# Reordering of start-up work around the first expert block: last fold item, first gathers and transposes, warm-up matmuls, and an adapter gather

A Trainium2 kernel in raw Bass, reviewed for correctness before it was run.

## The reference

~~~python
import numpy as np
import jax
import jax.numpy as jnp
def _softmax(x, axis=-1):
    return jax.nn.softmax(x, axis=axis)
def _gelu(x):
    return jax.nn.gelu(x, approximate=True)
def _silu(x):
    return jax.nn.silu(x)
def _sigmoid(x):
    return jax.nn.sigmoid(x)
def _layernorm(x, axis=-1, eps=1e-05):
    m = jnp.mean(x, axis=axis, keepdims=True)
    v = jnp.var(x, axis=axis, keepdims=True)
    return (x - m) / jnp.sqrt(v + eps)
def _scatter_add(tgt, idx, src, axis=0):
    return tgt.at[idx].add(src)
def _segment_sum(src, seg, n):
    return jax.ops.segment_sum(src, seg, n)
kernel_name = 'mk_adaln_ffn_d2_seqx_r8_36c87a'
def setup_inputs(seed: int=0):
    np.random.seed(seed)
    _w = jnp.asarray
    def _rec_inputs():
        import jax
        import jax.numpy as jnp
        _rk = jax.random.key(seed)
        x = -7.109e-05 + 0.9999 * jax.random.normal(jax.random.fold_in(_rk, 1), (128, 32, 256), jnp.float32)
        _lenS = 32 - jax.random.randint(jax.random.fold_in(_rk, 7), (128,), 0, max(1, 32 // 4) + 1, jnp.int32)
        _lenS2 = 32 - jax.random.randint(jax.random.fold_in(_rk, 8), (128,), 0, max(1, 32 // 4) + 1, jnp.int32)
        itok_B_0_7 = jax.random.randint(jax.random.fold_in(_rk, 11), (128,), 0, 8, jnp.int32)
        return (x, itok_B_0_7)
    x, itok_B_0_7 = _rec_inputs()
    def _L0_cond_setup():
        import jax, jax.numpy as jnp
        import numpy as np
        B, C, D, T, N_SUBJECTS = (128, 32, 32, 256, 8)
        key = jax.random.key(seed)
        kx, ks, kw = jax.random.split(key, 3)
        x = jax.random.normal(kx, (B, C, T), dtype=jnp.float32)
        subjects = jax.random.randint(ks, (B,), 0, N_SUBJECTS, dtype=jnp.int64)
        weights = jax.random.normal(kw, (N_SUBJECTS, C, D), dtype=jnp.float32) * (1.0 / C ** 0.5)
        return {'x': x, 'subjects': subjects, 'weights': weights}
    _L0_cond_all = _L0_cond_setup()
    _L0_cond_in = {k: v for k, v in _L0_cond_all.items() if k in ('weights',)}
    del _L0_cond_all
    def _L0_ffn_setup():
        import jax, jax.numpy as jnp
        import numpy as np
        B, T, D, E, H = (4, 256, 256, 4, 1024)
        TOPK = 2
        CAPACITY_FACTOR = 1
        key = jax.random.key(seed)
        k0, k1, k2, k3 = jax.random.split(key, 4)
        x = jax.random.normal(k0, (B, T, D), dtype=jnp.float32)
        Wg = jax.random.normal(k1, (D, E), dtype=jnp.float32) * 0.02
        bg = jnp.zeros((E,), dtype=jnp.float32)
        W1 = jax.random.normal(k2, (E, D, H), dtype=jnp.float32) * (1.0 / np.sqrt(D))
        W2 = jax.random.normal(k3, (E, H, D), dtype=jnp.float32) * (1.0 / np.sqrt(H))
        return {'x': x, 'Wg': Wg, 'bg': bg, 'W1': W1, 'W2': W2}
    _L0_ffn_all = _L0_ffn_setup()
    _L0_ffn_in = {k: v for k, v in _L0_ffn_all.items() if k in ('Wg', 'bg', 'W1', 'W2')}
    del _L0_ffn_all
    def _L1_cond_setup():
        import jax, jax.numpy as jnp
        import numpy as np
        def _lora_linear(x, W, A, B, adapter_indices):
            base = jnp.einsum('bsd,df->bsf', x, W)
            Ai = A[adapter_indices]
            Bi = B[adapter_indices]
            lora = jnp.einsum('bsr,brf->bsf', jnp.einsum('bsd,bdr->bsr', x, Ai), Bi)
            return base + lora
        key = jax.random.key(seed)
        ks = jax.random.split(key, 10)
        H, I, N, R = (256, 1024, 8, 16)
        B, S = (4, 256)
        std_h = 1.0 / np.sqrt(H)
        std_i = 1.0 / np.sqrt(I)
        x = jax.random.normal(ks[0], (B, S, H), dtype=jnp.float32)
        adapter_indices = jax.random.randint(ks[1], (B,), 0, N, dtype=jnp.int32)
        Wg = jax.random.normal(ks[2], (H, I), dtype=jnp.float32) * std_h
        Wu = jax.random.normal(ks[3], (H, I), dtype=jnp.float32) * std_h
        Wd = jax.random.normal(ks[4], (I, H), dtype=jnp.float32) * std_i
        Ag = jax.random.normal(ks[5], (N, H, R), dtype=jnp.float32) * std_h
        Bg = jnp.zeros((N, R, I), dtype=jnp.float32) + 0.01
        Au = jax.random.normal(ks[6], (N, H, R), dtype=jnp.float32) * std_h
        Bu = jnp.zeros((N, R, I), dtype=jnp.float32) + 0.01
        Ad = jax.random.normal(ks[7], (N, I, R), dtype=jnp.float32) * std_i
        Bd = jnp.zeros((N, R, H), dtype=jnp.float32) + 0.01
        return {'x': x, 'Wg': Wg, 'Wu': Wu, 'Wd': Wd, 'Ag': Ag, 'Bg': Bg, 'Au': Au, 'Bu': Bu, 'Ad': Ad, 'Bd': Bd, 'adapter_indices': adapter_indices}
    _L1_cond_all = _L1_cond_setup()
    _L1_cond_in = {k: v for k, v in _L1_cond_all.items() if k in ('Wg', 'Wu', 'Wd', 'Ag', 'Bg', 'Au', 'Bu', 'Ad', 'Bd')}
    del _L1_cond_all
    def _L1_ffn_setup():
        import jax, jax.numpy as jnp
        import numpy as np
        key = jax.random.key(seed)
        k1, k2, k3, k4 = jax.random.split(key, 4)
        B, S, D_IN, D_OUT = (4, 512, 256, 256)
        x = jax.random.normal(k1, (B, S, D_IN), dtype=jnp.float32)
        weight = jax.random.normal(k2, (D_OUT, D_IN), dtype=jnp.float32) * 0.02
        scale_weight = jax.random.uniform(k3, (D_OUT,), dtype=jnp.float32, minval=0.5, maxval=1.5)
        bias = jax.random.normal(k4, (D_OUT,), dtype=jnp.float32) * 0.02
        return {'x': x, 'weight': weight, 'scale_weight': scale_weight, 'bias': bias}
    _L1_ffn_all = _L1_ffn_setup()
    _L1_ffn_in = {k: v for k, v in _L1_ffn_all.items() if k in ('weight', 'scale_weight', 'bias')}
    del _L1_ffn_all
    return {'x': x, 'itok_B_0_7': itok_B_0_7, 'L0_cond_weights': _L0_cond_in['weights'], 'L0_ffn_Wg': _L0_ffn_in['Wg'], 'L0_ffn_bg': _L0_ffn_in['bg'], 'L0_ffn_W1': _L0_ffn_in['W1'], 'L0_ffn_W2': _L0_ffn_in['W2'], 'L1_cond_Wg': _L1_cond_in['Wg'], 'L1_cond_Wu': _L1_cond_in['Wu'], 'L1_cond_Wd': _L1_cond_in['Wd'], 'L1_cond_Ag': _L1_cond_in['Ag'], 'L1_cond_Bg': _L1_cond_in['Bg'], 'L1_cond_Au': _L1_cond_in['Au'], 'L1_cond_Bu': _L1_cond_in['Bu'], 'L1_cond_Ad': _L1_cond_in['Ad'], 'L1_cond_Bd': _L1_cond_in['Bd'], 'L1_ffn_weight': _L1_ffn_in['weight'], 'L1_ffn_scale_weight': _L1_ffn_in['scale_weight'], 'L1_ffn_bias': _L1_ffn_in['bias']}
def reference(x, itok_B_0_7, L0_cond_weights, L0_ffn_Wg, L0_ffn_bg, L0_ffn_W1, L0_ffn_W2, L1_cond_Wg, L1_cond_Wu, L1_cond_Wd, L1_cond_Ag, L1_cond_Bg, L1_cond_Au, L1_cond_Bu, L1_cond_Ad, L1_cond_Bd, L1_ffn_weight, L1_ffn_scale_weight, L1_ffn_bias):
    import jax
    import jax.numpy as jnp
    def _L0_cond_ref(x, subjects, weights):
        import jax, jax.numpy as jnp
        import numpy as np
        B, C, D, T, N_SUBJECTS = (128, 32, 32, 256, 8)
        w = weights[subjects]
        out = jnp.einsum('bct,bcd->bdt', x, w)
        return out
    def _L0_ffn_ref(x, Wg, bg, W1, W2):
        import jax, jax.numpy as jnp
        import numpy as np
        B, T, D, E, H = (4, 256, 256, 4, 1024)
        TOPK = 2
        CAPACITY_FACTOR = 1
        Bq, Tq, Dq = x.shape
        N = Bq * Tq
        capacity = int(N * CAPACITY_FACTOR / E)
        flat_x = x.reshape(N, Dq)
        logits = flat_x @ Wg + bg
        top_vals, top_idx = jax.lax.top_k(logits, TOPK)
        sparse = jnp.full_like(logits, -jnp.inf)
        sparse = sparse.at[jnp.arange(N)[:, None], top_idx].set(top_vals)
        probs = jax.nn.softmax(sparse, axis=-1)
        out = jnp.zeros_like(flat_x)
        for i in range(E):
            assigned = (top_idx == i).any(axis=-1)
            score = jnp.where(assigned, probs[:, i], -jnp.inf)
            sel_p, sel_idx = jax.lax.top_k(score, capacity)
            p = jnp.where(jnp.isfinite(sel_p), sel_p, 0.0)[:, None]
            tok = flat_x[sel_idx]
            h = jax.nn.gelu(tok @ W1[i], approximate=False)
            y = h @ W2[i] * p
            out = out.at[sel_idx].add(y)
        return out.reshape(Bq, Tq, Dq)
    def _L1_cond_ref(x, Wg, Wu, Wd, Ag, Bg, Au, Bu, Ad, Bd, adapter_indices):
        import jax, jax.numpy as jnp
        import numpy as np
        def _lora_linear(x, W, A, B, adapter_indices):
            base = jnp.einsum('bsd,df->bsf', x, W)
            Ai = A[adapter_indices]
            Bi = B[adapter_indices]
            lora = jnp.einsum('bsr,brf->bsf', jnp.einsum('bsd,bdr->bsr', x, Ai), Bi)
            return base + lora
        gate = _lora_linear(x, Wg, Ag, Bg, adapter_indices)
        up = _lora_linear(x, Wu, Au, Bu, adapter_indices)
        h = jax.nn.silu(gate) * up
        return _lora_linear(h, Wd, Ad, Bd, adapter_indices)
    def _L1_ffn_ref(x, weight, scale_weight, bias):
        import jax, jax.numpy as jnp
        import numpy as np
        w = weight * scale_weight[:, None]
        out = jnp.einsum('bsi,oi->bso', x, w) + bias
        return out
    x = x + _L0_ffn_ref(_L0_cond_ref(x, itok_B_0_7, L0_cond_weights), L0_ffn_Wg, L0_ffn_bg, L0_ffn_W1, L0_ffn_W2)
    x = x + _L1_ffn_ref(_L1_cond_ref(x, L1_cond_Wg, L1_cond_Wu, L1_cond_Wd, L1_cond_Ag, L1_cond_Bg, L1_cond_Au, L1_cond_Bu, L1_cond_Ad, L1_cond_Bd, itok_B_0_7), L1_ffn_weight, L1_ffn_scale_weight, L1_ffn_bias)
    return x
_drawn_inputs = setup_inputs
def setup_inputs(seed=0):
    import zlib
    import numpy as np
    out = dict(_drawn_inputs(seed))
    spreads = {'L0_ffn_bg': (0.0, 0.1),
     'L1_cond_Bg': (0.009999999776482582, 0.6),
     'L1_cond_Bu': (0.009999999776482582, 0.6),
     'L1_cond_Bd': (0.009999999776482582, 0.6)}
    factors = {'L1_cond_Ag': 6.321, 'L1_cond_Au': 6.276, 'L1_cond_Ad': 6.232, 'L1_ffn_bias': 3.367}
    for name, (base, spread) in spreads.items():
        noise = np.random.default_rng([zlib.crc32(name.encode()), seed]).standard_normal(out[name].shape)
        drawn = base * np.exp(spread * noise) if base else spread * noise
        out[name] = jnp.asarray(drawn.astype(out[name].dtype))
    for name, factor in factors.items():
        out[name] = (out[name] * factor).astype(out[name].dtype)
    return out
~~~

## The kernel before

This version passed the check below.

Parts that the change does not touch are left out, as marked.

~~~python
import concourse.bass as bass
from concourse import mybir
from contextlib import ExitStack
import numpy as np
P = 128
TOK, D, HID = 4096, 256, 1024
G = TOK // P
E, CAP = 4, 1024
EH = E // 2
Q = CAP // P
R2, Q2 = P // 2, 2 * CAP // P
KD, KH = D // P, HID // P
BT = 512
GB = BT // P
NB0, NB1 = E * CAP // BT, TOK // BT
NAD = 8
C = 2
SB = BT // 32
MAGIC = 12582912.0
LOG2E, LN2_HI, LN2_LO = 1.4426950408889634, 0.693145751953125, 1.4286068203094173e-06
EXP_C = [1 / 5040, 1 / 720, 1 / 120, 1 / 24, 1 / 6, 0.5, 1.0]
SEARCH_STEPS, SEARCH_BITS = 10, 3
HIGH_STEPS, LOW_BITS = 5, 15
CAND = 2 ** SEARCH_BITS - 1
SUMS = 4
RANK = 16
PAIR = 2
ROWB = 2 * HID
ROWP = D + E
DEAD = 65536.0
PLAN_BYTES = 9856
F_COLS = {"ident": P, "adapter": NAD, "gate_w": KD * 32, "subj_w": NAD * 32}
F2_COLS = {"cols": 11, "iota": P, "before": P, "restart": 2 * E * G, "behind": E * G, "gate_b": E,
           "scale": D, "out_bias": KD, "steps": HIGH_STEPS * CAND}
I_COLS = {"subj": G, "sample": TOK // 32}
# ... lines 36 to 52 left out
def adaln_moe_lora(nc, A, outT):
    f32, f32r, bf16 = mybir.dt.float32, mybir.dt.float32r, mybir.dt.bfloat16
    i32, u32, i16 = mybir.dt.int32, mybir.dt.uint32, mybir.dt.int16
    ALU, ACT, AX = mybir.AluOpType, mybir.ActivationFunctionType, mybir.AxisListType
    flat_rows = nc.dram_tensor("flat_rows", (TOK + P, ROWP), f32).ap()
    x1_rows = nc.dram_tensor("x1_rows", (TOK + P, D), f32).ap()
    b_rows = nc.dram_tensor("b_rows", (2 * P, ROWB), f32).ap()
    bd_rows = nc.dram_tensor("bd_rows", (2 * P, D), f32).ap()
    ctx = ExitStack()
    with ctx:
# ... lines 63 to 72 left out
        def sem(name):
            return ctx.enter_context(nc.semaphore(name))
# ... lines 75 to 129 left out
        cursor[0] = work_at
        w1, w2 = two("w1", [P, KD, HID]), two("w2", [P, KH, D])
        w1_raw, w2_raw = sb("w1_raw", [P, KD, HID], f32), sb("w2_raw", [P, KH, D], f32)
        pos_r, pos_q = sb("pos_r", [P, E, G, C], bf16), sb("pos_q", [P, E, G, C], bf16)
# ... lines 134 to 155 left out
        XT_PARTS = [(0, 1024), (1024, 1024), (2048, 1024), (3072, BT), (3584, BT)]
# ... lines 157 to 232 left out
        bank = [ctx.enter_context(nc.psum_tensor(f"bank{i}", [P, BT], f32)) for i in range(8)]
# ... lines 234 to 243 left out
        raw1_in, raw2_in = sem("raw1_in"), sem("raw2_in")
        flat_out = sem("flat_out")
        x1_init, spare_out = sem("x1_init"), sem("spare_out")
        zeroed = sem("zeroed")
        z_mm, z_ev, z_tr, z_in, blocks_in = sem("z_mm"), sem("z_ev"), sem("z_tr"), sem("z_in"), sem("blocks_in")
        mix_rows, mixed = sem("mix_rows"), sem("mixed")
        prob_in, rows_in, slot_in = sem("prob_in"), sem("rows_in"), sem("slot_in")
        logit_mm = sem("logit_mm")
        fold_in, item_mm, item_ev = sem("fold_in"), sem("item_mm"), sem("item_ev")
        ident_in = sem("ident_in")
        hi0, lo0 = sem("hi0"), sem("lo0")
# ... lines 255 to 281 left out
        def pieces(t):
            n = max(1, 1024 // t.shape[2])
            return [slice(a, min(a + n, t.shape[1])) for a in range(0, t.shape[1], n)]
        def halves(raw, hi, lo, k, n=BT):
            return [(raw[:, k, i:i + n], hi[:, k, i:i + n], lo[:, k, i:i + n]) for i in range(0, lo.shape[2], n)]
        def rows_of(raw, hi, lo, n):
            return [(raw[:, i:i + n, :], hi[:, i:i + n, :], lo[:, i:i + n, :]) for i in range(0, lo.shape[1], n)]
        SPLITS1 = [*(p for r, w in ((wg_raw, wg), (wu_raw, wu)) for k in range(KD) for p in halves(r, *w, k)),
                   *rows_of(a_raw[:, 0:KD, :], *ag, KD), *rows_of(a_raw[:, KD:2 * KD, :], *au, KD),
                   *halves(b_raw[:, :, 0:HID], *bg, 0), *halves(b_raw[:, :, HID:2 * HID], *bu, 0),
                   *rows_of(raw_wd, *wd, 2), *rows_of(raw_bd, *bd, 1)]
        SPLIT_STEPS = [*range(13, 17), *range(21, 25), 29, 30, 31, *range(32, 38), 42, 43]
        assert len(SPLITS1) == len(SPLIT_STEPS)
        ITEMS = G + KH // 2 + 1
        ROWS_FIRST = 12
        ROW_STEPS = [2] * SEARCH_STEPS
        assert ROWS_FIRST + sum(ROW_STEPS) == G and len(ROW_STEPS) == SEARCH_STEPS
        LAST0 = KH * NB0
        STEPS0 = LAST0 + 2 * KH
        MAKE_STEPS = (6, 8, 10, 12)
        def step0(s):
            b = min(max(s // KH - 1, 0), NB0 - 1)
            part = int(KH <= s < 2 * KH or s >= LAST0 + KH)
            n = BT // 2 if b in (0, NB0 - 1) else BT
            return b, s % KH, part, slice(part * n, (part + 1) * n), slice(0, n)
        PLAN_STEPS = [*range(5 * KH + 2, 6 * KH + 2), *range(7 * KH, 8 * KH)]
        WAIT_ROWS, FOLDS_FIRST = 2, 2
        FIRST_BANKS = (6, 7, 4, 5)
        LO_W1, LO_ALL = 2 * KD, 2 * KD + 2
        def parts_before(b):
            return GB + KD * (b - 1) if b else 0
        out_v = outT.rearrange("k p (s n) -> p k s n", n=32)
        def last_stores(queue, side):
            t, n = NB1 - 1, SB // 4
            mine = [[(2 * j + side) * n + i for i in range(n)] for j in range(2)]
            to = [[queue.value_load(sample_at[0:1, t * SB + i:t * SB + i + 1], min_val=0, max_val=TOK // 32 - 1) for i in half]
                  for half in mine]
            for j in range(2):
                queue.wait_ge(out_ev, KD * (NB1 + j))
                for i, s_ in zip(mine[j], to[j]):
                    queue.dma_start(out_v[:, :, bass.ds(s_, 1), :], out_sb[1][:, :, i * 32:(i + 1) * 32].unsqueeze(2)
                                    ).then_inc(out_done[1], 16)
        block = ctx.enter_context(nc.Block())
        @block.sync
        def _(sp):
            xT_v = A["xT"].rearrange("(k p) n -> p k n", p=P)
            x_v = A["x"].rearrange("(g p) d -> p g d", p=P)
            sp.dma_start(pack_i[:, :], A["pack_i"]).then_inc(pack_in, 16)
            sp.dma_start(pack_f[:, :], A["pack_f"]).then_inc(pack_in, 16)
            for i, (at_, n) in enumerate(XT_PARTS):
                sp.dma_start(xT[i][:, :, :], xT_v[:, :, at_:at_ + n]).then_inc(xT_in[i], 16)
            sp.dma_start(pack_f2[:, :], A["pack_f2"]).then_inc(pack2_in, 16)
            sp.wait_ge(xT_in[2], 16)
            for i in range(8):
                sp.dma_start(x_sb[:, i * GB:(i + 1) * GB, 0:D], x_v[:, i * GB:(i + 1) * GB, :]).then_inc(x_in[i], 16)
            sp.wait_ge(x_in[5], 16)
            def load_w1(e):
# ... lines 339 to 346 left out
            for rows, n in ((x1_rows, D), (flat_rows, ROWP)):
                sp.dma_start(rows[TOK:TOK + P, :], zeros[:, 0:n]).then_inc(spare_out, 16)
            wg_v = A["L1_cond_Wg"].rearrange("(k p) n -> p k n", p=P)
            flat_v = flat_rows[0:TOK].rearrange("(p g) d -> p g d", g=G)
            for i in range(8):
                if i == ROWS_FIRST // GB:
                    sp.wait_ge(flat_out, 16 * i)
                sp.wait_ge(rows_in, i + 1)
                sp.dma_start(flat_v[:, i * GB:(i + 1) * GB, :], x_sb[:, i * GB:(i + 1) * GB, :]).then_inc(flat_out, 16)
                if i == ROWS_FIRST // GB - 1:
                    sp.wait_ge(raw0_in, 16)
# ... lines 358 to 382 left out
                sp.wait_ge(w1_new, KH * (e - 1))
                sp.wait_ge(w2_new, KH * (e - 1))
                load_w1(e)
                load_w2(e)
            sp.wait_ge(lo1, len(SPLITS1))
            for i, part in enumerate(b_all):
                sp.dma_start(b_rows[i * P:(i + 1) * P, :], part[:, 0, 0:ROWB].bitcast(f32)).then_inc(b_out, 16)
                sp.dma_start(bd_rows[i * P:(i + 1) * P, :], part[:, 0, ROWB:].bitcast(f32)).then_inc(b_out, 16)
            for t in range(NB1 - 1):
                sp.wait_ge(out_ev, KD * (t + 1))
                for i in range(SB):
                    s_ = sp.value_load(sample_at[0:1, t * SB + i:t * SB + i + 1], min_val=0, max_val=TOK // 32 - 1)
                    sp.dma_start(out_v[:, :, bass.ds(s_, 1), :], out_sb[t % 2][:, :, i * 32:(i + 1) * 32].unsqueeze(2)
                                 ).then_inc(out_done[t % 2], 16)
            last_stores(sp, 0)
            sp.wait_ge(out_done[0], 16 * SB * NB1 // 2)
            sp.wait_ge(out_done[1], 16 * SB * NB1 // 2)
        @block.gpsimd
        def _(pool):
            pool.memset(zeros[:, :], 0.0).then_inc(zeroed, 1)
            pool.memset(subj_block[:, :, :], 0.0).then_inc(zeroed, 1)
            pool.memset(mix[:, :, :], 0.0).then_inc(zeroed, 1)
            pool.wait_ge(zeroed, 3)
            pool.wait_ge(mix_rows, 1)
            pool.tensor_copy(mix[96:128, :, 96:128], mix_row[96:128, :, :]).then_inc(mixed, 1)
            def gather(b):
                e, half = b // 2, b % 2
                pool.wait_ge(route_out, e + 1)
                if b:
                    pool.wait_ge(xsT, parts_before(b))
                    pool.wait_ge(slot_in, b)
                for q in range(GB):
                    pool.indirect_dma_start(
                        out=xg[:, q, :], out_offset=None, in_=flat_rows[:, :],
                        in_offset=bass.IndirectOffsetOnAxis(ap=slot_row[:, e, half * GB + q:half * GB + q + 1], axis=0),
                    ).then_inc(gathered[q], 16)
            def scatter(b):
                e, half = b // 2, b % 2
                if b:
                    pool.wait_ge(scattered, 16 * GB * b)
                for q in range(GB):
                    pool.wait_ge(y_out, GB * b + q + 1)
                    pool.indirect_dma_start(
                        out=x1_rows[:, :],
                        out_offset=bass.IndirectOffsetOnAxis(ap=slot_row[:, e, half * GB + q:half * GB + q + 1], axis=0),
                        in_=y_sb[half][:, q, :], in_offset=None, compute_op=ALU.add).then_inc(scattered, 16)
            pool.wait_ge(mixed, 4)
            pool.wait_ge(fold_w_in, 48)
            pool.tensor_tensor(wfT_s[:, :, :], wfT[:, :, :], wf_scale.unsqueeze(1).to_broadcast([P, KD, D]),
                               ALU.mult).then_inc(fold_in, 1)
            pool.wait_ge(flat_out, 128)
            pool.wait_ge(spare_out, 32)
            gather(0)
            for b in range(NB0):
                if b + 1 < NB0:
                    gather(b + 1)
                if b == 2:
                    pool.wait_ge(x1_init, 64)
                    scatter(0)
                if b >= 2:
                    scatter(b - 1)
            def gather_b(t):
                if t >= 2:
                    pool.wait_ge(acc1, t - 1)
                pool.indirect_dma_start(
                    out=b_pair[t % 2][:, :].bitcast(f32), out_offset=None, in_=b_rows[:, :],
                    in_offset=bass.IndirectOffsetOnAxis(ap=b_row[:, t:t + 1], axis=0)).then_inc(b_in[t % 2], 16)
            def gather_bd(t):
                if t >= 2:
                    pool.wait_ge(acc1, t - 1)
                for i in range(2 if t == NB1 - 1 else 1):
                    pool.indirect_dma_start(
                        out=bd_pair[t % 2][:, i, :].bitcast(f32), out_offset=None, in_=bd_rows[:, :],
                        in_offset=bass.IndirectOffsetOnAxis(ap=bd_row[:, i, t:t + 1], axis=0)).then_inc(bd_in[t % 2], 16)
            def gather_x1(t):
                if t >= 2:
                    pool.wait_ge(x1_t, KD * (t - 1))
                for q in range(GB):
                    pool.indirect_dma_start(
                        out=x1_sb[t % 2][:, q, :], out_offset=None, in_=x1_rows[:, :],
                        in_offset=bass.IndirectOffsetOnAxis(ap=x1_row[:, t * GB + q:t * GB + q + 1], axis=0),
                    ).then_inc(x1_in[t % 2], 16)
            pool.wait_ge(b_out, 64)
            pool.wait_ge(packed_in, 1)
            for t in range(2):
                gather_b(t)
            pool.wait_ge(ids_in, 4)
            pool.wait_ge(xsT, parts_before(NB0))
            pool.wait_ge(slot_in, NB0)
            pool.wait_ge(scattered, 16 * GB * (NB0 - 1))
            for q in range(GB):
                pool.indirect_dma_start(
                    out=x1_first[:, q, :], out_offset=None, in_=x1_rows[:, :],
                    in_offset=bass.IndirectOffsetOnAxis(ap=x1_row[:, q:q + 1], axis=0)).then_inc(first_in, 16)
            pool.wait_ge(first_in, 16 * GB)
            scatter(NB0 - 1)
            pool.wait_ge(scattered, 16 * GB * NB0)
            gather_x1(1)
            for t in range(2):
                gather_bd(t)
            for t in range(2, NB1):
                gather_x1(t)
                gather_b(t)
                gather_bd(t)
        @block.scalar
        def _(act):
            act.wait_ge(pack_in, 32)
            act.activation(ident_r[:, :], ident, ACT.Copy).then_inc(ident_in, 1)
            act.wait_ge(zeroed, 2)
            for j in range(4):
                r = slice(32 * j, 32 * j + 32)
                last = act.activation(subj_block[r, :, r], subj_w[r, :, :], ACT.Copy)
            last.then_inc(blocks_in, 1)
            for q in range(4):
                act.wait_ge(z_mm, q + 1)
                act.activation(zT[:, q, :], bank[q][:, 0:2 * P], ACT.Copy).then_inc(z_ev, 1)
            act.wait_ge(mix_rows, 1)
            act.wait_ge(zeroed, 3)
            for j in range(3):
                r = slice(32 * j, 32 * j + 32)
                act.activation(mix[r, :, r], mix_row[r, :, :], ACT.Copy).then_inc(mixed, 1)
            act.wait_ge(pack2_in, 16)
            act.activation(vals[:, :, 0], cols[:, 0:1].to_broadcast([P, G]), ACT.Copy)
            act.activation(vals[:, :, 1], iota[:, 1:G + 1], ACT.Copy).then_inc(vals_in, 1)
            for n in range(ITEMS - 1):
                act.wait_ge(item_mm, n + 1)
                src = bank[n % 4]
                if n < G:
                    last = act.activation(x_sb[:, n, 0:D], src[:, 0:D], ACT.Copy)
                else:
                    last = act.activation(raw_wd[:, 2 * (n - G):2 * (n - G) + 2, :],
                                          src[:, :].rearrange("p (a n) -> p a n", a=2), ACT.Copy)
                last.then_inc(item_ev, 1)
                if n < G and n % GB == GB - 1 and n >= ROWS_FIRST - 1:
                    if n == ROWS_FIRST - 1:
# ... lines 518 to 521 left out
                if n in (ROWS_FIRST + 3, ROWS_FIRST + 5):
                    k = (n - ROWS_FIRST - 3) // 2
                    if k == 0:
                        act.wait_ge(raw0_in, 16)
                    act.activation(w1[0][:, k, :], w1_raw[:, k, :], ACT.Copy).then_inc(hi0, 1)
                if n == G - 1:
                    act.wait_ge(raw0_in, 32)
                    for a in pieces(w2_raw):
                        act.activation(w2[0][:, a, :], w2_raw[:, a, :], ACT.Copy).then_inc(hi0, 1)
                    act.activation(warm[:, :], cols[:, 0:1], ACT.Gelu)
            def first_hi(c):
                act.wait_ge(xsT, c + 1)
                act.activation(xs[0][0][:, :, c * P:(c + 1) * P],
# ... lines 535 to 540 left out
            def slot_scales(b):
                act.activation(slot_p[:, b // 2, b % 2 * GB:(b % 2 + 1) * GB], xg[:, :, D + b // 2], ACT.Copy).then_inc(slot_in, 1)
            def rows_of_y(b, quarters):
                e = b // 2
                if b >= 2 and quarters[0] == 0:
                    act.wait_ge(scattered, 16 * GB * (b - 1))
                for q in quarters:
                    if b == NB0 - 1 and q >= 2:
                        act.wait_ge(down0, STEPS0 - GB + q + 2)
                    elif q == 0:
                        act.wait_ge(down0, KH * (b + 2))
                    act.activation(y_sb[b % 2][:, q, :], y_at(b, q), ACT.Copy,
                                   scale=slot_p[:, e, (b % 2) * GB + q:(b % 2) * GB + q + 1]).then_inc(y_out, 1)
            def last_hi(q):
                if q >= 2:
                    act.wait_ge(down0, STEPS0 - GB + q + 2)
                elif q == 0:
                    act.wait_ge(down0, KH * (NB0 + 1))
                act.activation(y_last[0][:, q, :], y_at(NB0 - 1, q), ACT.Copy,
                               scale=slot_p[:, E - 1, GB + q:GB + q + 1]).then_inc(y_hi, 1)
            def adapter_column(t, par, i):
                at_ = act.value_load(pair_at[0:1, bass.ds(2 * t + i, 1)], min_val=0, max_val=P - RANK)
                r = slice(i * RANK, (i + 1) * RANK)
                for j in range(2):
                    act.activation(a_pair[par][:, 0:KD, 2 * j:2 * j + 2, r],
                                   a_all[j][:, 0:2 * KD, bass.ds(at_, RANK)].bitcast(f32).rearrange("p (i k) r -> p k i r", i=2),
                                   ACT.Copy)
                return act.activation(ad_pair[par][:, :, r], a_raw[:, 2 * KD:, bass.ds(at_, RANK)], ACT.Copy)
            first_hi(0)
            act.wait_ge(item_mm, ITEMS)
            act.activation(raw_bd[:, 0, :], bank[(ITEMS - 1) % 4][:, 0:D], ACT.Copy).then_inc(item_ev, 1)
            first_hi(1)
            for s in range(STEPS0):
                b, h, part, _, n = step0(s)
                act.wait_ge(up0, s + 1)
                if s >= 4:
                    act.wait_ge(down0, s - 3)
                act.activation(hid[s % 4][0][:, n], bank[s % 2][:, n], ACT.Gelu)
                if s >= 2:
                    act.wait_ge(hid0, s - 1)
                act.activation(hf[s % 2][:, n], bank[s % 2][:, n], ACT.Gelu).then_inc(gelu0, 1)
                if s in (1, 2):
                    first_hi(s + 1)
                if s == 2:
                    slot_scales(0)
                if s in SPLIT_STEPS:
                    i = SPLIT_STEPS.index(s)
                    if i == 0:
                        act.wait_ge(wg_in, 16)
                    if i == 4:
                        act.wait_ge(raw1_in, 48)
                    if i == 10:
                        act.wait_ge(raw2_in, 48)
                    act.activation(SPLITS1[i][1], SPLITS1[i][0], ACT.Copy).then_inc(hi1, 1)
                if h == 1 and part and b:
                    rows_of_y(b, (0, 1))
                    for q in range(2):
                        last_hi(q)
                elif h == 1 and b:
                    rows_of_y(b - 1, range(GB))
                if s == LAST0 + KH + 3:
                    act.wait_ge(packed_in, 1)
                    act.wait_ge(lo1, len(SPLITS1))
                    adapter_column(0, 0, 0)
                if s == LAST0 + KH + 5:
                    adapter_column(0, 0, 1).then_inc(a_in, 1)
                if h in (4, 6) and b + 1 < NB0 and (b or part):
                    slots_hi(b + 1, (4, 6).index(h), bank[6])
                if b % 2 and b < NB0 - 1:
                    if h == 0:
                        act.wait_ge(raw0_in, 32 * (b // 2 + 2))
                    hc = slice(h * P, (h + 1) * P)
                    act.activation(w1[0][:, :, hc], w1_raw[:, :, hc], ACT.Copy).then_inc(nw_hi, 1)
                    if h >= 2:
                        act.wait_ge(down0, s - 1)
# ... lines 616 to 672 left out
        def _(dve):
# ... lines 674 to 925 left out
            route_read(0)
            def first_lo(c):
                dve.wait_ge(xs_hi, c + 1)
                hi, lo = (t[:, :, c * P:(c + 1) * P] for t in xs[0])
# ... lines 930 to 1020 left out
                dve.wait_ge(ids_in, 6)
                dve.tensor_copy(slot_f[:, :], slot_row[:, E - 1, GB:2 * GB])
                link(dve.scalar_tensor_tensor(first_id[:, :, :], iota[:, 0:32].unsqueeze(1).to_broadcast([P, SB, 32]), float(G),
                                              over(row_at[:, :], 32), ALU.mult, ALU.add))
            def picked(q):
                dve.tensor_scalar(pick[:, q, :], first_id[:, :, :].rearrange("p s n -> p (s n)"), slot_f[:, q:q + 1], None,
                                  ALU.is_equal).then_inc(pick_in, 1)
            def last_lo(q):
                dve.wait_ge(y_hi, q + 1)
                dve.scalar_tensor_tensor(y_last[1][:, q, :], y_at(NB0 - 1, q), slot_p[:, E - 1, GB + q:GB + q + 1],
                                         y_last[0][:, q, :].bitcast(f32), ALU.mult, ALU.subtract).then_inc(y_lo, 1)
            behind_all(later, 2)
            dve.wait_ge(ranked, 2)
            prefixes(later)
            for k in range(KD):
                dve.wait_ge(hi0, k + 1)
                for at_ in range(0, HID, HID // 2):
                    dve.tensor_tensor(w1[1][:, k, at_:at_ + HID // 2], w1_raw[:, k, at_:at_ + HID // 2],
                                      w1[0][:, k, at_:at_ + HID // 2].bitcast(f32), ALU.subtract).then_inc(lo0, 1)
            first_w2_lo(0)
            for c in range(2):
                first_lo(c)
            first_w2_lo(1)
            for s in range(STEPS0):
                b, h, part, _, n = step0(s)
                hi, lo = hid[s % 4]
                dve.wait_ge(gelu0, s + 1)
                dve.tensor_tensor(lo[:, n], hf[s % 2][:, n], hi[:, n].bitcast(f32), ALU.subtract).then_inc(hid0, 1)
                if s in (1, 2):
                    first_lo(s + 1)
                if h in (4, 6) and b + 1 < NB0 and (b or part):
                    slots_lo(b + 1, (4, 6).index(h), bank[6])
                if s == 3:
                    quarters(later)
                if s == 4:
                    positions(later)
                if s in MAKE_STEPS:
                    route_make(1, MAKE_STEPS.index(s))
                if 0 < b < E - 1 and 1 <= h < 5:
                    if h == 1:
                        dve.wait_ge(route_mm, b + 1)
                    route_make(b + 1, h - 1)
                if b < E - 1 and h == 7 and (b or part):
                    route_read(b + 1)
                if s in SPLIT_STEPS:
                    i = SPLIT_STEPS.index(s)
                    dve.wait_ge(hi1, i + 1)
                    dve.tensor_tensor(SPLITS1[i][2], SPLITS1[i][0], SPLITS1[i][1].bitcast(f32), ALU.subtract).then_inc(lo1, 1)
                if b % 2 and b < NB0 - 1:
                    hc = slice(h * P, (h + 1) * P)
                    new_lo(w1[1][:, :, hc], w1[0][:, :, hc], w1_raw[:, :, hc], w1_new)
                    if h >= 2:
                        new_lo(w2[1][:, h - 2, :], w2[0][:, h - 2, :], w2_raw[:, h - 2, :], w2_new)
                if b and b % 2 == 0 and h < 2:
                    new_lo(w2[1][:, KH - 2 + h, :], w2[0][:, KH - 2 + h, :], w2_raw[:, KH - 2 + h, :], w2_new)
                if b == 4 and h < 2:
                    count_adapters() if h == 0 else rank_samples()
                if s in PLAN_STEPS:
                    i = PLAN_STEPS.index(s)
                    choose_pair(i // 2) if i % 2 == 0 else fill_tile(i // 2)
                if s == LAST0:
# ... lines 1082 to 1209 left out
        def _(pe):
            def product(out, lhs, rhs, start, stop):
# ... lines 1212 to 1214 left out
                return pe.matmul(out, ll, rh, start=False, stop=stop, skip_group_check=True)
            def at(parts, *index):
                return tuple(p[index] for p in parts)
            every = slice(None)
            pe.wait_ge(pack_in, 32)
# ... lines 1220 to 1245 left out
            pe.wait_ge(mixed, 4)
            def item(n):
                if G <= n < ITEMS - 1:
                    for a in range(2):
                        fold_half(n, a)
                    return
                if n >= 4:
                    pe.wait_ge(item_ev, n - 3)
                out = bank[n % 4]
                if n < G:
# ... lines 1256 to 1262 left out
            def fold_half(n, a):
                if n == G:
                    pe.wait_ge(fold_in, 1)
                if a == 0:
                    pe.wait_ge(item_ev, n - 3)
                h = 2 * (n - G) + a
                for k in range(KD):
# ... lines 1270 to 1273 left out
            for n in range(ROWS_FIRST):
                item(n)
            for i in range(SEARCH_STEPS):
                for hf_, into in enumerate((bank[7], bank[5])):
# ... lines 1278 to 1283 left out
                for n in range(ROWS_FIRST + sum(ROW_STEPS[:i]), ROWS_FIRST + sum(ROW_STEPS[:i + 1])):
                    item(n)
            for i, es in enumerate((slice(0, 1), slice(1, E))):
                pe.wait_ge(ranks_in, i + 1)
# ... lines 1288 to 1291 left out
            for n in range(G, G + FOLDS_FIRST):
                item(n)
            def keep_busy(n, into, parts):
                for _ in range(n):
                    pe.matmul(into[:, :], parts[0][:, 0, 0:P], parts[0][:, 0, 0:BT], start=True, stop=True)
            def route(e):
                if e:
                    pe.wait_ge(route_out, e)
                for g in range(G):
                    if g % (G // 4) == 0:
                        pe.wait_ge(route_in, 4 * e + g // (G // 4) + 1)
                    for j in range(2):
                        last = pe.matmul(bank[7][j * R2:(j + 1) * R2, 0:Q * C], onehot_r[:, g, :],
                                         slotted[:, g, j * Q:(j + 1) * Q, :].rearrange("p q c -> p (q c)"),
                                         start=g == 0, stop=g == G - 1, tile_position=(0, j * R2))
                last.then_inc(route_mm, 1)
            def slots_transposed(b, k, into):
                pe.wait_ge(xs_lo, parts_before(b) + k)
                for c in range(GB):
                    pe.wait_ge(gathered[c], 16 * (b + 1))
                    last = pe.transpose(into[:, c * P:(c + 1) * P].bitcast(f32r), xg[:, c, k * P:(k + 1) * P].bitcast(f32r), ident_r[:, :])
                last.then_inc(xsT, 1)
            route(0)
            for n in range(G + FOLDS_FIRST, ITEMS - 1):
                item(n)
            pe.wait_ge(ident_in, 1)
            pe.wait_ge(hi0, KD)
            def first_transposed(c):
                pe.wait_ge(gathered[c], 16)
                for k in range(KD):
                    last = pe.transpose(bank[FIRST_BANKS[c]][:, k * P:(k + 1) * P].bitcast(f32r),
                                        xg[:, c, k * P:(k + 1) * P].bitcast(f32r), ident_r[:, :])
                last.then_inc(xsT, 1)
            first_transposed(0)
            item(ITEMS - 1)
            first_transposed(1)
            pe.wait_ge(item_ev, ITEMS)
            keep_busy(WAIT_ROWS, bank[2], w1)
            pe.wait_ge(lo0, LO_W1)
            def first_up(out, c):
                (w_hi, w_lo), (x_hi, x_lo) = w1, xs[0]
                for k in range(KD):
                    for i, w in enumerate((w_hi, w_lo)):
                        pe.matmul(out, w[:, k, 0:P], x_hi[:, k, c], start=k == 0 and i == 0, stop=False, skip_group_check=True)
                pe.wait_ge(xs_lo, 2)
                for k in range(KD):
                    last = pe.matmul(out, w_hi[:, k, 0:P], x_lo[:, k, c], start=False, stop=k == KD - 1, skip_group_check=True)
                return last
            def down(s, split=False):
                b, h, part, _, n = step0(s)
                if s == 0:
                    pe.wait_ge(lo0, LO_ALL)
                pe.wait_ge(hid0, s + 1)
                if h == 0 and b >= 2 and not part:
                    pe.wait_ge(y_out, GB * (b - 1))
                if b % 2 == 0 and b:
                    pe.wait_ge(w2_new, KH * (b // 2 - 1) + h + 1)
                for i in range(n.stop // P):
                    q = 2 * part + i
                    last = product(y_at(b, q), at(hid[s % 4], every, slice(i * P, (i + 1) * P)), at(w2, every, h, every),
                                   start=h == 0 and (q % 2 == 0 or b == NB0 - 1), stop=h == KH - 1)
                    if split:
                        last.then_inc(down0, 1)
                if not split:
                    last.then_inc(down0, 1)
            for s in range(STEPS0):
                b, h, part, c, n = step0(s)
                if s >= 2:
                    pe.wait_ge(gelu0, s - 1)
                if h == 0 and not part and b:
                    pe.wait_ge(xs_lo, parts_before(b + 1))
                if b % 2 == 0 and b:
                    pe.wait_ge(w1_new, KH * (b // 2 - 1) + h + 1)
                if s in (0, KH):
                    pe.wait_ge(xs_hi, 2 * part + 2)
                if s == KH:
                    pe.wait_ge(xs_lo, 2 * part + 2)
                if s == 0:
                    last = first_up(bank[s % 2][:, n], c)
                else:
                    for k in range(KD):
                        last = product(bank[s % 2][:, n], at(w1, every, k, slice(h * P, (h + 1) * P)),
                                       at(xs[b % 2], every, k, c), start=k == 0, stop=k == KD - 1)
                last.then_inc(up0, 1)
                if s >= 2:
                    down(s - 2)
                if s in (1, 2):
                    first_transposed(s + 1)
                if h in (3, 5) and b + 1 < NB0 and (b or part):
                    slots_transposed(b + 1, (3, 5).index(h), bank[6])
                if h == 6 and b < E - 1 and (b or part):
                    route(b + 1)
                if s == LAST0 + KH - 1:
                    pe.wait_ge(placed, 1)
                    pe.wait_ge(y_out, GB * (NB0 - 1))
                    pe.matmul(bank[2][:, 0:P], sample_id[:, 0, :], goes_is[:, :], start=True, stop=True)
                    for i in range(2):
                        last = pe.matmul(bank[2][:, P:2 * P], sample_id[:, 1 + i, :], goes_is[:, :], start=i == 0, stop=i == 1)
                    last.then_inc(ids_mm, 1)
            down(STEPS0 - 2)
            pe.wait_ge(ids_in, 6)
            pe.wait_ge(first_in, 16 * GB)
            for k in range(KD):
                for c in range(GB):
                    last = pe.transpose(bank[2 + k][:, c * P:(c + 1) * P].bitcast(f32r),
                                        x1_first[:, c, k * P:(k + 1) * P].bitcast(f32r), ident_r[:, :])
                last.then_inc(x1_t, 1)
            down(STEPS0 - 1, split=True)
            def x1_transposed(par, loads, prior, k, into):
                pe.wait_ge(x1_in[par], loads)
                pe.wait_ge(*prior)
                for c in range(GB):
                    last = pe.transpose(into[:, c * P:(c + 1) * P].bitcast(f32r), x1_sb[par][:, c, k * P:(k + 1) * P].bitcast(f32r), ident_r[:, :])
                last.then_inc(x1_t, 1)
            def low_rank_down(t, par, steps):
                pe.wait_ge(prod1, KH * t + steps[-1] + 1)
# ... lines 1408 to 1526 left out
            for k in range(KD):
                from_last(k)
            def first_hi(k, h, sides=(0, 1)):
                hc = slice(h * P, (h + 1) * P)
                for i in sides:
# ... lines 1532 to 1534 left out
                    pe.matmul(out, w_lo[:, k, hc], x1s[0][0][:, k, :], start=False, stop=False, skip_group_check=True)
            def first_lo(h):
                hc = slice(h * P, (h + 1) * P)
                for i, (w_hi, _) in enumerate((wg, wu)):
# ... lines 1539 to 1543 left out
            for h in range(2):
                first_hi(0, h)
            pe.wait_ge(x1_act, KD)
            first_hi(1, 0, (0,))
            pe.wait_ge(x1_lo, KD)
            pe.wait_ge(a_in, 1)
            low_rank(0)
            first_hi(1, 0, (1,))
            first_lo(0)
            first_hi(1, 1)
            first_lo(1)
            for h in range(2):
                pair_half(0, 0, 0, ug[0], bank[h], h, gate1, 0)
# ... lines 1557 to 1571 left out
def kernel(**inputs):
# ... lines 1573 to 1581 left out
    small = {
        **consts,
        "gate_w": gate_w.reshape(P, KD * 32),
        "subj_w": np.tile(a["L0_cond_weights"].transpose(1, 0, 2).reshape(32, NAD * 32), (4, 1)),
# ... lines 1586 to 1607 left out
    args = {n[3:]: nc.dram_tensor(n, v.shape, _mybir.dt.from_np(v.dtype), kind="ExternalInput").ap()
            for n, v in arrays.items()}
    outT = nc.dram_tensor("outT", (KD, P, TOK), _mybir.dt.float32, kind="ExternalOutput").ap()
# ... lines 1611 to 1615 left out
~~~

## The change

The change aims to shorten the wait between the end of routing for expert 0 and its first matmul. The last fold item now runs before the first gathered rows are transposed, and the warm-up matmuls sit between the first two transposes. The third and fourth transposes are spread over steps 1 and 3, so that step 2 carries no extra work. The gather of the second tile's adapter rows moves behind the latency-critical `x1_first` gathers, and the pool waits for the flat rows inside `gather(0)`.

~~~diff
--- before.py
+++ after.py
@@ -306,8 +306,9 @@
             return b, s % KH, part, slice(part * n, (part + 1) * n), slice(0, n)
         PLAN_STEPS = [*range(5 * KH + 2, 6 * KH + 2), *range(7 * KH, 8 * KH)]
         WAIT_ROWS, FOLDS_FIRST = 2, 2
         FIRST_BANKS = (6, 7, 4, 5)
+        LATE_STEPS = (1, 3)
         LO_W1, LO_ALL = 2 * KD, 2 * KD + 2
         def parts_before(b):
             return GB + KD * (b - 1) if b else 0
         out_v = outT.rearrange("k p (s n) -> p k s n", n=32)
@@ -407,8 +408,11 @@
             pool.tensor_copy(mix[96:128, :, 96:128], mix_row[96:128, :, :]).then_inc(mixed, 1)
             def gather(b):
                 e, half = b // 2, b % 2
                 pool.wait_ge(route_out, e + 1)
+                if b == 0:
+                    pool.wait_ge(flat_out, 128)
+                    pool.wait_ge(spare_out, 32)
                 if b:
                     pool.wait_ge(xsT, parts_before(b))
                     pool.wait_ge(slot_in, b)
                 for q in range(GB):
@@ -429,10 +433,8 @@
             pool.wait_ge(mixed, 4)
             pool.wait_ge(fold_w_in, 48)
             pool.tensor_tensor(wfT_s[:, :, :], wfT[:, :, :], wf_scale.unsqueeze(1).to_broadcast([P, KD, D]),
                                ALU.mult).then_inc(fold_in, 1)
-            pool.wait_ge(flat_out, 128)
-            pool.wait_ge(spare_out, 32)
             gather(0)
             for b in range(NB0):
                 if b + 1 < NB0:
                     gather(b + 1)
@@ -463,18 +465,18 @@
                         in_offset=bass.IndirectOffsetOnAxis(ap=x1_row[:, t * GB + q:t * GB + q + 1], axis=0),
                     ).then_inc(x1_in[t % 2], 16)
             pool.wait_ge(b_out, 64)
             pool.wait_ge(packed_in, 1)
-            for t in range(2):
-                gather_b(t)
+            gather_b(0)
             pool.wait_ge(ids_in, 4)
             pool.wait_ge(xsT, parts_before(NB0))
             pool.wait_ge(slot_in, NB0)
             pool.wait_ge(scattered, 16 * GB * (NB0 - 1))
             for q in range(GB):
                 pool.indirect_dma_start(
                     out=x1_first[:, q, :], out_offset=None, in_=x1_rows[:, :],
                     in_offset=bass.IndirectOffsetOnAxis(ap=x1_row[:, q:q + 1], axis=0)).then_inc(first_in, 16)
+            gather_b(1)
             pool.wait_ge(first_in, 16 * GB)
             scatter(NB0 - 1)
             pool.wait_ge(scattered, 16 * GB * NB0)
             gather_x1(1)
@@ -565,11 +567,11 @@
                     act.activation(a_pair[par][:, 0:KD, 2 * j:2 * j + 2, r],
                                    a_all[j][:, 0:2 * KD, bass.ds(at_, RANK)].bitcast(f32).rearrange("p (i k) r -> p k i r", i=2),
                                    ACT.Copy)
                 return act.activation(ad_pair[par][:, :, r], a_raw[:, 2 * KD:, bass.ds(at_, RANK)], ACT.Copy)
-            first_hi(0)
             act.wait_ge(item_mm, ITEMS)
             act.activation(raw_bd[:, 0, :], bank[(ITEMS - 1) % 4][:, 0:D], ACT.Copy).then_inc(item_ev, 1)
+            first_hi(0)
             first_hi(1)
             for s in range(STEPS0):
                 b, h, part, _, n = step0(s)
                 act.wait_ge(up0, s + 1)
@@ -578,11 +580,11 @@
                 act.activation(hid[s % 4][0][:, n], bank[s % 2][:, n], ACT.Gelu)
                 if s >= 2:
                     act.wait_ge(hid0, s - 1)
                 act.activation(hf[s % 2][:, n], bank[s % 2][:, n], ACT.Gelu).then_inc(gelu0, 1)
-                if s in (1, 2):
-                    first_hi(s + 1)
-                if s == 2:
+                if s in LATE_STEPS:
+                    first_hi(2 + LATE_STEPS.index(s))
+                if s == LATE_STEPS[1]:
                     slot_scales(0)
                 if s in SPLIT_STEPS:
                     i = SPLIT_STEPS.index(s)
                     if i == 0:
@@ -1045,10 +1047,10 @@
                 b, h, part, _, n = step0(s)
                 hi, lo = hid[s % 4]
                 dve.wait_ge(gelu0, s + 1)
                 dve.tensor_tensor(lo[:, n], hf[s % 2][:, n], hi[:, n].bitcast(f32), ALU.subtract).then_inc(hid0, 1)
-                if s in (1, 2):
-                    first_lo(s + 1)
+                if s in LATE_STEPS:
+                    first_lo(2 + LATE_STEPS.index(s))
                 if h in (4, 6) and b + 1 < NB0 and (b or part):
                     slots_lo(b + 1, (4, 6).index(h), bank[6])
                 if s == 3:
                     quarters(later)
@@ -1321,13 +1323,14 @@
                 for k in range(KD):
                     last = pe.transpose(bank[FIRST_BANKS[c]][:, k * P:(k + 1) * P].bitcast(f32r),
                                         xg[:, c, k * P:(k + 1) * P].bitcast(f32r), ident_r[:, :])
                 last.then_inc(xsT, 1)
+            item(ITEMS - 1)
             first_transposed(0)
-            item(ITEMS - 1)
+            pe.wait_ge(item_ev, ITEMS - 1)
+            keep_busy(WAIT_ROWS, bank[2], w1)
             first_transposed(1)
             pe.wait_ge(item_ev, ITEMS)
-            keep_busy(WAIT_ROWS, bank[2], w1)
             pe.wait_ge(lo0, LO_W1)
             def first_up(out, c):
                 (w_hi, w_lo), (x_hi, x_lo) = w1, xs[0]
                 for k in range(KD):
@@ -1374,10 +1377,10 @@
                                        at(xs[b % 2], every, k, c), start=k == 0, stop=k == KD - 1)
                 last.then_inc(up0, 1)
                 if s >= 2:
                     down(s - 2)
-                if s in (1, 2):
-                    first_transposed(s + 1)
+                if s in LATE_STEPS:
+                    first_transposed(2 + LATE_STEPS.index(s))
                 if h in (3, 5) and b + 1 < NB0 and (b or part):
                     slots_transposed(b + 1, (3, 5).index(h), bank[6])
                 if h == 6 and b < E - 1 and (b or part):
                     route(b + 1)
~~~

## The check

The check is the build for the chip, then a run in the instruction-level simulator with its race detector on. The run must end, and the outputs must be finite and agree with the reference within bounds. The ways it can end:

A. it passes
B. a data race: two accesses to the same memory (SBUF, PSUM or DRAM) that nothing orders, a PSUM bank conflict among them
C. a semaphore race: a wait that different increments can meet, or an increment or clear that is not ordered with a wait and can change what the wait sees
D. deadlock or hang: instructions wait on each other for ever, whether the build finds the cycle, the simulator stops, or the run times out
E. NaN or inf turns up in an output or on the way
F. wrong values: finite, but they differ from the reference by more than the check allows
G. a read of memory that was never written or still holds another tile's data, or an access out of bounds
H. the build refuses the kernel: no space, an operand or instruction that the hardware rules do not allow, or a check of the builder such as low-precision accumulation
I. the chip stops the program with an error

## The review, before the run

The riskiest change is the early use of bank 2.
- `keep_busy(WAIT_ROWS, bank[2], w1)` now runs after `pe.wait_ge(item_ev, ITEMS - 1)`, which is a wait for 36; before it was 37.
- Items use `bank[n % 4]`. The last item in bank 2 is 34, and ScalarE frees it when `item_ev` reaches 35. ScalarE evacuates in order, so 36 covers it.
- Item 36 lies in bank 0 and can still be unread while bank 2 is written, which is harmless.
- The first write of bank 0 at step 0 follows the retained `pe.wait_ge(item_ev, ITEMS)`.
- The weights that `keep_busy` reads are covered by `pe.wait_ge(hi0, KD)`.

Item 36 is now ahead of `first_transposed(0)`.
- It waits for `item_ev` 33, so item 32 has left bank 0. ScalarE reaches 36 in its item loop without any wait on `xsT`.
- ScalarE then waits for `item_mm` 37, copies `raw_bd`, and only then runs `first_hi(0)`. PE issues item 36 before it needs `gathered[0]`. PE and ScalarE swap in the same direction, so no cycle arises.
- Item 36's operands were probably made safe by `fold_in`, which follows `fold_w_in` 48 on the pool. Its exact operands are in omitted lines.

Banks 6, 7, 4 and 5 for the first transposes.
- Bank 7 holds the result of `route(0)`. `gathered[1]` follows `route_out`, so that result has been read.
- Bank 6 is written no earlier relative to the gather than before.
- Banks 4 and 5 are filled at steps 1 and 3. Step 8 waits for `xs_hi` 4 and `xs_lo` 4, so both are read before the second half of block 0 starts.
- The next tenant of bank 6 is `slots_transposed(1, 0, bank[6])` at step 11, which waits for `xs_lo` 4.
- The placement of `y_at` is not shown. The first half of block 0 must avoid banks 4 and 5, because the older order already had `first_transposed(2)` live in bank 4 when `down(0)` ran, and wrote `first_transposed(3)` to bank 5 before `down(1)`.

Step 3 across the engines.
- PE waits for `gelu0` 2 and, inside `down(1)`, for `hid0` 2. It then transposes chunk 3, taking `xsT` to 4.
- ScalarE waits for `up0` 4 and `hid0` 2, increments `gelu0` to 4, and waits for `xsT` 4.
- VectorE waits for `gelu0` 4 and then for `xs_hi` 4.
- The chain runs one way. All three engines use the same `LATE_STEPS` tuple, so chunk numbers and counts match.

Reuse of `xg`: `slot_scales(0)` stays after `first_hi(3)`, so all four gathers have landed. `gather(1)` still waits for `xsT` 4 and `slot_in` 1. It is released one step later but is needed only at step 11.

Pool waits: `flat_out` 128 and `spare_out` 32 moved inside `gather(0)`, still ahead of its DMAs. Only the order of the waits changed.

`gather_b(1)`: it is issued later, after `b_out` 64 and `packed_in`. It increments its own `b_in[1]` and has no wait of its own for t < 2. Steps up to 79 and `scatter(NB0 - 1)` belong to the first layer and do not need tile 1's adapter rows. The `first_in` wait for 64 counts only the four `x1_first` DMAs.

Semaphores: `item_ev`, `item_mm`, `xsT`, `xs_hi` and `xs_lo` keep their totals and their single in-order producers.

Numerics, shapes and dtypes are unchanged. Every value is still computed by the same instructions, and no allocation was added.

Least trust goes to `raw_bd`. Its ScalarE write used to follow `gathered[0]` by way of PE order, and with it `route_out` 1 and `flat_out` 128. Now it follows only item 36. If its bytes overlapped a buffer still read by the row stores or by VectorE's routing work, this would be a new race. `raw_wd` is already written at items 32 to 35 without those orderings, so a neighbouring allocation should be safe, but the layout is not shown.

Chances: A 0.91, B 0.04, C 0.01, D 0.02, E 0.00, F 0.01, G 0.01, H 0.00, I 0.00.

Forecast: A

## The result

The version passed the check. It also gave the right result on a Trainium2 chip.

## An earlier try

An earlier version of this change failed with a data race:

~~~text
PsumBankConflict: PSUM bank conflict (core 0): PE WRITE(bank2) and the earlier Activation READ(bank2) both use PSUM bank 2, partitions 0-31, and nothing orders them: the earlier instruction is Activation instruction #62 and engine PE is only synchronized with Activation instructions through #60. Two engines may not access one 2048-byte PSUM bank within the same 32-partition quadrant at the same time, reads included and whether or not their bytes overlap (here partitions 0-127 on Activation and 0-127 on PE): the bank is one single-ported RAM per partition and the hardware does not arbitrate. On trn2 the NEFF runs to completion and NRT reports TRAINIUM_NC_ERROR_TYPE_PSUM_COLLISION (NRT_EXEC_COMPLETED_WITH_ERR, code 1004), a colliding read can return corrupted data and a colliding Activation or DVE write is mostly dropped; measured for every pairing of a PE write, an Activation read or write and a DVE read or write in one block, clean across quadrants and across banks. Order the two with a semaphore wait, or put them on different banks. (neuron-cc's scheduler fences such pairs, in a pass concourse does not run; Tile serializes the accesses to each PSUM bank.)
[cut]
~~~

From that version to this one:

~~~diff
--- before.py
+++ after.py
@@ -1320,18 +1320,19 @@
             pe.wait_ge(hi0, KD)
             def first_transposed(c):
                 pe.wait_ge(gathered[c], 16)
                 for k in range(KD):
                     last = pe.transpose(bank[FIRST_BANKS[c]][:, k * P:(k + 1) * P].bitcast(f32r),
                                         xg[:, c, k * P:(k + 1) * P].bitcast(f32r), ident_r[:, :])
                 last.then_inc(xsT, 1)
             item(ITEMS - 1)
             first_transposed(0)
+            pe.wait_ge(item_ev, ITEMS - 1)
             keep_busy(WAIT_ROWS, bank[2], w1)
             first_transposed(1)
             pe.wait_ge(item_ev, ITEMS)
             pe.wait_ge(lo0, LO_W1)
             def first_up(out, c):
                 (w_hi, w_lo), (x_hi, x_lo) = w1, xs[0]
                 for k in range(KD):
                     for i, w in enumerate((w_hi, w_lo)):
                         pe.matmul(out, w[:, k, 0:P], x_hi[:, k, c], start=k == 0 and i == 0, stop=False, skip_group_check=True)
~~~

## Which parts matter

Each of these was run through the same check:

- the change without its part at lines 411 to 434 (from `if b:`) of the kernel before: passed the check
- the change without its part at lines 1325 to 1379 (from `first_transposed(0)`) of the kernel before: passed the check

## Why

**Bank 2 and the warm-up matmuls.** This place decided the matter. `ITEMS` is 32 + 4 + 1 = 37, so items 0 to 36 go through `bank[n % 4]`, and the last tenant of bank 2 is item 34. ScalarE reads it out and brings `item_ev` to 35.

In code order PE runs `item(ITEMS - 1)`, then `first_transposed(0)`, then the warm-up. Of `item_ev`, item 36 waits only for 33, which frees bank 0 from item 32 and says nothing of item 34. The line `pe.wait_ge(item_ev, ITEMS - 1)` asks for 36. ScalarE evacuates in order, so bank 2 has been read by then.

The earlier try lacked exactly that line. The checker reported a PE write of bank 2 against Activation #62, with PE synchronized only through #60. That distance of two fits items 34 and 32, one activation each. The kernel before the change needed no such line, because `keep_busy` stood after the wait for 37. By the count a wait for 35 would also do, and one for 34 would not. Neither was run.

The new wait cannot block itself. ScalarE reaches 36 from items up to 35, which PE issued earlier.

**Item 36 against the first transposes.** ScalarE now waits for `item_mm` 37 before `first_hi(0)`. PE issues item 36 before it needs `gathered[0]`. With the PE part at lines 1325 to 1379 left out, the check still passed. In that order PE runs `first_transposed(0)`, which itself waits only for the gather, and then item 36. So freedom from deadlock does not depend on both engines swapping together.

**Chunks 2 and 3.** The link between engines is the semaphore chain. ScalarE waits for `xsT` at `c + 1`, and VectorE waits for `xs_hi` at `c + 1`. PE waits for `xs_hi` and `xs_lo` of 4 at step 8. Steps 1 and 3 both come before that. The same run with the PE part left out shows that PE may keep steps 1 and 2 while the others use 1 and 3. In that pairing correctness rests on the counts, without the three engines sharing a tuple.

**`slot_scales(0)`.** It reads a column of all four parts of `xg` and has no wait of its own. Its cover is `first_hi(3)`, whose wait for `xsT` 4 follows PE's waits on all four `gathered` semaphores. The change moves it with `LATE_STEPS[1]`. Left at `s == 2`, it would have followed only `xsT` 3, and nothing shown would order it with the fourth gather (not run). `gather(1)` overwrites `xg` only after `xsT` 4 and `slot_in` 1.

**Pool waits.** The waits for `flat_out` 128 and `spare_out` 32 still precede the first gather; only their order relative to `route_out` 1 changed. The run without this part passed, so it does not matter to the check.

**`gather_b(1)`.** It keeps its place after `b_out` 64 and `packed_in`, and counts on `b_in[1]`. The later `first_in` wait for 64 counts only the four `x1_first` DMAs.

**What is not settled.** No run isolated the `gather_b(1)` move or the new place of the `raw_bd` copy. Both stand on the pass of the whole version. Several operands and `y_at` lie in lines left out. Whether any time was saved is not shown.

## On a chip

The result states that this version gave the right values on a Trainium2 chip, so values are not left open for that run; speed is. The Trainium skill's page on PSUM says that a bank collision does not stop the program but can corrupt reads and drop writes, so lasting safety rests on the semaphore count in the code, not on one good run.

## The review in hindsight

The forecast was right, and the deciding step was the first one: "The last item in bank 2 is 34, and ScalarE frees it when `item_ev` reaches 35", followed by the check that 36 covers it. The earlier try failed at precisely this place, so the count there carried the verdict.

Two arguments, neither of them wrong, leaned on more than was needed. The review closed the chunk moves with "All three engines use the same `LATE_STEPS` tuple, so chunk numbers and counts match", and closed the item swap with "PE and ScalarE swap in the same direction". The run with the PE part left out passed with neither holding. In that run the order came from the semaphore waits, among them those on `xsT`, `xs_hi` and `item_mm`, which the review also listed.

Naming `raw_bd` as the least trusted place was fair given the hidden layout. The pass of the whole version gives no sign of a race there.

## What to carry to other kernels

When a warm-up or dummy matmul moves ahead of a wait, find the last reader of the PSUM bank it writes and count the semaphore value that reader produces. A wait inherited from a neighbouring instruction may cover another bank: here 33 freed bank 0, while bank 2 needed at least 35. A result that nobody uses still occupies the bank, and the check reports its write as a conflict when nothing orders it with another engine's access to that bank within the same 32-partition quadrant.
